# A change to a kernel

A Trainium2 kernel in raw Bass. Each change is traced through the code before it is run; then its result is given, and at the end why.

## The inputs

From the reference program:

~~~python
kernel_name = 'mk_conv_attn_hybrid_d2_conv_nchw256_r2_80fec1'
~~~

The reference program's inputs, by name, type and shape:

~~~text
x: float32 [8, 128, 32, 32]
L0_conv_ln_w: float32 [128]
L0_conv_ln_b: float32 [128]
L0_conv_in_proj_w: float32 [584, 128]
L0_conv_conv_w: float32 [320, 1, 3, 3]
L0_conv_conv_b: float32 [320]
L0_conv_A_log: float32 [8]
L0_conv_D: float32 [8]
L0_conv_dt_bias: float32 [8]
L0_conv_rms_w: float32 [256]
L0_conv_out_proj_w: float32 [128, 256]
L1_attn_Wk: float32 [1024, 128]
L1_attn_Wq: float32 [1024, 128]
L1_attn_Wv: float32 [1024, 128]
L1_attn_Wu: float32 [128, 1024]
L1_attn_bu: float32 [128]
L1_ffn_router_w: float32 [8, 128]
L1_ffn_w1: float32 [8, 341, 128]
L1_ffn_w2: float32 [8, 128, 341]
L1_ffn_w3: float32 [8, 341, 128]
~~~

## The kernel

This version passes the check below. Parts that the changes do not touch are left out, as marked.

~~~python
from contextlib import ExitStack
import concourse.bass as bass
from concourse import mybir
P = 128
HALF = 512
NH = 8
HD = 32
DI = NH * HD
NS = 32
TAPS = 3
NEG = -1.0e30
EPS = 1e-5
# ... lines 13 to 18 left out
def hybrid_kernel(nc, x, ln_w, ln_b, in_w, conv_w, conv_b, A_log, D, dt_bias, rms_w, out_w,
# ... lines 20 to 22 left out
    NC = L // P
    NT = B * NC
    E, HF, _ = w1.shape
    RH = HH // 2
    CB = 2 * NS
# ... lines 28 to 31 left out
    with ctx:
# ... lines 33 to 36 left out
        psum = ctx.enter_context(nc.psum_tensor("psum", [P, 8 * HALF], F32))
        bank = [psum[:, i * HALF:(i + 1) * HALF] for i in range(8)]
        def psum_pair(i, width):
            return psum[:, i * HALF:i * HALF + width]
        ident = sb("ident", [P, P])
# ... lines 42 to 82 left out
        with scan:
# ... lines 84 to 88 left out
            G = NT
# ... lines 90 to 115 left out
            BC = sb1("BC", [NS, 2, 2, L])
            zs = sb1("zs", [P, NC, DI])
            thz = sb1("thz", [P, 2 * DI])
# ... lines 119 to 132 left out
            tok = sb1("tok", [P, 4, DI + NS])
            Ldec = sb1("Ldec", [P, 2, NH, P])
            edec = sb1("edec", [NS, 2, NC * NH])
            totals = sb1("totals", [NS, NC * NH])
            ones_col = sb1("ones_col", [P, 1])
            xdt = sb1("xdt", [P, 2, DI])
# ... lines 139 to 142 left out
            Xd = sb1("Xd", [P, 2, DI])
            S = sb1("S", [NS, 2, DI])
            faded = sb1("faded", [NS, DI])
            y1 = sb1("y1", [P, 4, DI])
            ysq = sb1("ysq", [P, DI])
# ... lines 148 to 157 left out
            out_nat = acc[:, 1, 0:DI]
            names = """x_in stx_ready mvx_ready vx_ready rstd_ready xt_ready tb_ready xn_ready proj_ready pad_copied
                zproj_ready z_tanh zs_ready dtproj_ready dtabs_ready dte_ready dtln_ready dA_ready acs_ready nacs_ready eacs_ready
                conv_done tap_scaled tap_added th_made th_ready xs_ready thc_made thc_ready bcs_ready bc_ready resid_T resid_ready
                tok_ready tok_copied seg_ready decay_ready gl_ready xd_ready xdt_ready st_ready state_ready y_ready y_drained
                to_end_ready shift_ready yg_ready ssq_ready ms_ready rs_ready b6_ready yT_copied t_ready t_drained mv_ready ve_ready rs2_ready lnx_ready
                xnT_copied dve_step pool_step pad_zero s_faded edec_ready sums_apart chooser""".split()
            s = {n: scan_sems.enter_context(nc.semaphore(n)) for n in names}
            def need(engine, name, count):
                if count > 0:
                    engine.wait_ge(s[name], count)
            T9 = TAPS * TAPS
            FIRST = 2 - 2 * NC
            LAST = G + 7
            def front(step):
                return step // NC + 1, step // NC + 2, step % NC
            def has(n):
                return 0 <= n < B
            with nc.Block() as block:
                @block.sync
                def _(sp):
# ... lines 179 to 204 left out
                    sp.wait_ge(s["y_ready"], (B - 1) * NC)
# ... lines 206 to 208 left out
                def _(pool):
                    g_ = nc.gpsimd
                    g_.memset(ident[:, :], 1.0).then_inc(s["pool_step"], 1)
# ... lines 212 to 220 left out
                    for m in (ident, ident_bf):
# ... lines 222 to 237 left out
                    def deviation(n):
                        pool.wait_ge(s["mvx_ready"], 2 * (n + 1))
                        need(pool, "xt_ready", 2 * n)
                        g_.tensor_tensor(rstd[:, :], mvx[:, :, 1], epst[:, 0:1].to_broadcast([P, NC]), ALU.add).then_inc(s["vx_ready"], 1)
# ... lines 242 to 247 left out
                    def fade(g):
# ... lines 249 to 251 left out
                        pool.wait_ge(s["state_ready"], g)
                        g_.tensor_tensor(faded[:, :].rearrange("p (h d) -> p h d", d=HD),
                                         S[:, g % 2, :].rearrange("p (h d) -> p h d", d=HD),
                                         edec[:, (g // NC) % 2, g % NC * NH:(g % NC + 1) * NH].unsqueeze(2).to_broadcast([NS, NH, HD]), ALU.mult).then_inc(s["s_faded"], 1)
                    def add_taps(n, taps):
                        for tap in taps:
# ... lines 258 to 260 left out
                            if tap == 1:
                                need(pool, "bcs_ready", n)
                                g_.tensor_tensor(accC[:, :], tapC[:, 0, :], tapC[:, 1, :], ALU.add).then_inc(s["tap_added"], 2)
                            else:
                                pool.wait_ge(s["tap_added"], n * T9 + tap)
                                g_.tensor_tensor(accC[:, :], accC[:, :], tapC[:, tap % 3, :], ALU.add).then_inc(s["tap_added"], 1)
                    def silu_x(n, m):
                        pool.wait_ge(s["th_ready"], 2 * n + m + 1)
                        need(pool, "y_ready", (n - 1) * NC)
# ... lines 270 to 280 left out
                    def chunk_in(g):
                        n, c = g // NC, g % NC
                        pool.wait_ge(s["tok_copied"], g + 1)
                        need(pool, "y_ready", g - 1)
                        need(pool, "xd_ready", g - 1)
                        xs3 = tok[:, g % 4, 0:DI].rearrange("p (h d) -> p h d", d=HD)
# ... lines 287 to 289 left out
                    def chunk_end(g):
                        pool.wait_ge(s["to_end_ready"], g + 1)
                        pool.wait_ge(s["xdt_ready"], g + 1)
                        need(pool, "st_ready", g - 1)
                        g_.tensor_tensor(Xd[:, g % 2, :].rearrange("p (h d) -> p h d", d=HD),
# ... lines 295 to 301 left out
                    def chunk_rs(g):
                        pool.wait_ge(s["ssq_ready"], g + 1)
                        need(pool, "t_drained", g - 3)
                        g_.tensor_tensor(rs[:, g % 4:g % 4 + 1], ssq[:, g % 4:g % 4 + 1], epst[:, :], ALU.add).then_inc(s["ms_ready"], 1)
                        pool.wait_ge(s["ms_ready"], g + 1)
                        g_.tensor_tensor(rs[:, g % 4:g % 4 + 1], rs[:, g % 4:g % 4 + 1], mhalf[:, :], ALU.pow).then_inc(s["rs_ready"], 1)
                    def chunk_rs2(g):
                        pool.wait_ge(s["mv_ready"], g + 1)
                        need(pool, "lnx_ready", g - 3)
                        g_.tensor_tensor(rs2[:, g % 4:g % 4 + 1], mv[:, g % 4, 1:2], epst[:, :], ALU.add).then_inc(s["ve_ready"], 1)
# ... lines 312 to 314 left out
                    for step in range(FIRST, LAST):
                        n, nn, j = front(step)
                        if 0 <= step - 3 < G:
                            chunk_rs(step - 3)
                        if 0 <= step - 1 < G:
                            chunk_end(step - 1)
                        if 0 <= step < G:
                            chunk_in(step)
                        if 0 <= step - 2 < G:
                            chunk_gate(step - 2)
                        if 0 <= step - 1 < G:
                            fade(step - 1)
                        if 0 <= step - 4 < G:
                            chunk_rs2(step - 4)
                        if has(n):
# ... lines 330 to 337 left out
                        if has(nn) and j == 5:
                            deviation(nn)
                @block.tensor
                def _(pe):
# ... lines 342 to 344 left out
                    for j in range(5):
# ... lines 346 to 348 left out
                        t.transpose(bank[j % 2][:, 0:n], in_nat[0:n, j, :], ident[0:n, 0:n]).then_inc(setup_T, 1)
                    for j in range(2):
                        pe.wait_ge(setup_copied, 4 + j)
                        t.transpose(bank[(5 + j) % 2][:, 0:P], out_nat[:, j * P:(j + 1) * P], ident[:, :]).then_inc(setup_T, 1)
# ... lines 353 to 359 left out
                    def turn_back(n, hf):
                        spare_free("xn_ready", 2 * n + hf + 1)
                        pe.wait_ge(s["xt_ready"], 2 * n + hf + 1)
                        for j in range(4):
                            last = t.transpose(spare[:, j * P:(j + 1) * P], xt[:, 4 * hf + j, :], ident[:, :])
                        last.then_inc(s["tb_ready"], 1)
                    def residual(n, hf):
                        spare_free("resid_ready", 2 * n + hf + 1)
                        pe.wait_ge(s["x_in"], 16 * (n + 1))
                        for j in range(4):
                            c = 4 * hf + j
                            last = t.transpose(spare[:, j * P:(j + 1) * P], x_in_sb[:, c * P:(c + 1) * P], ident[:, :])
                        last.then_inc(s["resid_T"], 1)
                    def project(n, u):
# ... lines 374 to 377 left out
                        t.matmul(spare[0:w, :], inT[:, DI + m * P:DI + m * P + w], xn[:, n % 2, hf * HALF:(hf + 1) * HALF],
                                 start=True, stop=True).then_inc(s["proj_ready"], 1)
                    def project_dt(n):
                        need(pe, "state_ready", states[0])
                        need(pe, "nacs_ready", n)
                        pe.wait_ge(s["xn_ready"], 2 * (n + 1))
                        for c in range(NC):
                            last = t.matmul(bank[5][:, DI + c * NH:DI + (c + 1) * NH], xn[:, n % 2, c * P:(c + 1) * P], inT[:, 576:584],
                                            start=True, stop=True)
                        last.then_inc(s["dtproj_ready"], 1)
                    def cumulate(n):
                        need(pe, "state_ready", states[0])
                        pe.wait_ge(s["dA_ready"], n + 1)
                        t.matmul(bank[5][:, DI:DI + NC * NH], upto[:, :], dA[:, n % 2, 0:NC * NH], start=True, stop=True)
                        t.matmul(bank[5][0:NS, DI + NC * NH:DI + 2 * NC * NH], ones_col[:, 0:1].to_broadcast([P, NS]), dA[:, n % 2, 0:NC * NH],
                                 start=True, stop=True)
                        t.matmul(bank[5][:, 384:512], dA[:, n % 2, :], upto[:, :], start=True, stop=True).then_inc(s["acs_ready"], 1)
                    def project_z(n, u):
                        spare_free("zs_ready", 4 * n + u + 1)
                        pe.wait_ge(s["xn_ready"], 2 * (n + 1))
                        for k in range(2):
                            c = 2 * u + k
                            last = t.matmul(spare[:, k * DI:(k + 1) * DI], xn[:, n % 2, c * P:(c + 1) * P], inT[:, 0:DI],
# ... lines 401 to 403 left out
                    def chunk_in(g):
                        n, c = g // NC, g % NC
                        sl = slice(c * P, (c + 1) * P)
                        pb = bank[g % 2]
                        if c == 0:
                            pe.wait_ge(s["xs_ready"], 2 * (n + 1))
                            pe.wait_ge(s["bc_ready"], 4 * (n + 1))
                        need(pe, "gl_ready", g - 1)
                        for m in range(2):
                            t.transpose(pb[:, m * P:(m + 1) * P], xsC[:, n % 2, m, sl], ident[:, :])
                        t.transpose(pb[:, DI:DI + NS], BC[:, n % 2, 0, sl], ident[0:NS, 0:NS])
                        t.matmul(pb[:, 384:512], BC[:, n % 2, 0, sl], BC[:, n % 2, 1, sl], start=True, stop=True).then_inc(s["tok_ready"], 1)
                    def chunk_seg(g):
                        n, c = g // NC, g % NC
                        if c == 0:
                            pe.wait_ge(s["sums_apart"], n + 1)
                        need(pe, "decay_ready", g)
                        for j in range(2):
                            seg = bank[2 + j][:, :].rearrange("p (h q) -> p h q", q=P)
                            t.matmul(seg, ident_bf[:, :], mask_after[:, :].unsqueeze(1).to_broadcast([P, 4, P]), start=True, stop=False)
                            t.matmul(seg, halves[:, n % 2, :], minus_one[:, c, 4 * j:4 * j + 4].unsqueeze(2).to_broadcast([P, 4, P]),
                                     start=False, stop=False)
                            last = t.matmul(seg, group_ones[:, 2 * c + j:2 * c + j + 1].to_broadcast([P, P]), apart[:, n % 2, :, :], start=False, stop=True)
                        last.then_inc(s["seg_ready"], 1)
                    def chunk_turn(step):
                        need(pe, "yT_copied", min(step - 3, G))
                        need(pe, "xnT_copied", min(step - 6, G))
                        need(pe, "t_drained", min(step - 3, G))
                        if 0 <= step - 3 < G:
                            g = step - 3
                            pe.wait_ge(s["yg_ready"], g + 1)
                            for j in range(2):
                                last = t.transpose(bank[6][:, j * P:(j + 1) * P], y1[:, g % 4, j * P:(j + 1) * P], ident[:, :])
                        if 0 <= step - 6 < G:
                            g = step - 6
                            pe.wait_ge(s["lnx_ready"], g + 1)
                            last = t.transpose(bank[6][:, 256:384], xnt[:, g % 2, :], ident[:, :])
                        last.then_inc(s["b6_ready"], 1)
                    def chunk_out(g):
                        pe.wait_ge(s["yT_copied"], g + 1)
                        need(pe, "xnT_copied", g - 2)
                        for j in range(2):
                            last = t.matmul(bank[6][:, 384:512], yT[:, g % 2, j, :], outT[:, j, :], start=(j == 0), stop=(j == 1))
                        last.then_inc(s["t_ready"], 1)
                    def chunk_y(g):
                        n, c = g // NC, g % NC
                        sl = slice(c * P, (c + 1) * P)
                        pe.wait_ge(s["xd_ready"], g + 1)
                        need(pe, "state_ready", g)
# ... lines 453 to 460 stand in the diff
                        for h in range(NH):
                            if h % 4 == 0:
                                m = h // 4
                                t.matmul(bank[4][:, DI + m * P:DI + (m + 1) * P], xsC[:, n % 2, m, sl], skip_w[:, m, :], start=True, stop=False)
                            last = t.matmul(bank[4][:, DI + h * HD:DI + (h + 1) * HD], Ldec[:, g % 2, h, :],
                                            xdt[:, g % 2, h * HD:(h + 1) * HD], start=False, stop=(h % 4 == 3))
                        if c:
                            last = t.matmul(bank[4][:, 0:DI], BC[:, n % 2, 1, sl], S[:, g % 2, :], start=True, stop=True)
                        last.then_inc(s["y_ready"], 1)
                    small_drained = [None, 0]
                    for step in range(FIRST, LAST):
                        n, nn, j = front(step)
                        if 0 <= step < G:
                            chunk_in(step)
                        if 3 <= step < G + 6:
                            chunk_turn(step)
                        if 0 <= step < G:
                            chunk_seg(step)
                        if has(n):
                            if j == 0:
                                project(n, 2)
                            if j == 1:
                                project(n, 4)
                            if j == 4:
                                project_z(n, 0)
                            if j == 5:
                                project_z(n, 1)
                        if has(n - 1) and j == 3:
                            project_z(n - 1, 2)
                        if has(nn):
                            if j == 2:
                                residual(nn, 0)
                            if j == 6:
                                turn_back(nn, 0)
                            if j == 7:
                                project(nn, 0)
                        if 0 <= step - 3 < G:
                            chunk_out(step - 3)
                        small = None
                        if has(n):
                            if j == 0:
                                project_dt(n)
                                small = ("dtabs_ready", n + 1)
                            if j == 3:
                                cumulate(n)
                                small = ("nacs_ready", n + 1)
                        if 0 <= step - 1 < G:
                            chunk_y(step - 1)
                        if small:
                            small_drained[:] = small
                        if has(n):
# ... lines 512 to 515 left out
                        if has(n - 1) and j == 3:
                            project_z(n - 1, 3)
                        if has(nn):
                            if j == 2:
                                residual(nn, 1)
                            if j == 6:
                                turn_back(nn, 1)
                            if j == 7:
                                project(nn, 1)
                @block.scalar
                def _(act):
                    a_ = nc.scalar
                    act.wait_ge(consts_in, 16 * N_CONST)
                    a_.activation(aexp[:, :], alog[:, :], ACT.Exp).then_inc(a_exp, 1)
# ... lines 530 to 533 left out
                    def turned_back(n, hf):
                        act.wait_ge(s["tb_ready"], 2 * n + hf + 1)
                        need(act, "zproj_ready", 4 * (n - 1))
                        a_.activation(xn[:, n % 2, hf * HALF:(hf + 1) * HALF], spare, ACT.Identity, scale=lnw[:, 0:1], bias=lnb[:, 0:1]
                                      ).then_inc(s["xn_ready"], 1)
                    def normalise(n, hf):
                        act.wait_ge(s["shift_ready"], n + 1)
                        need(act, "tb_ready", 2 * (n - 1) + hf + 1)
                        for c in range(4 * hf, 4 * hf + 4):
                            last = a_.activation(xt[:, c, :], t_all[:, n * NC + c, :], ACT.Identity, scale=rstd[:, c:c + 1],
                                                 bias=shift[:, c:c + 1])
                        last.then_inc(s["xt_ready"], 1)
                    def residual(n, hf):
                        act.wait_ge(s["resid_T"], 2 * n + hf + 1)
                        a_.activation(t_all[:, n * NC + 4 * hf:n * NC + 4 * hf + 4, :].rearrange("p a q -> p (a q)"), spare, ACT.Copy
                                      ).then_inc(s["resid_ready"], 1)
                    def pad_copy(n, u):
                        m, hf = u // 2, u % 2
                        act.wait_ge(s["proj_ready"], 6 * n + u + 1)
                        if m < 2:
                            if hf == 0:
                                need(act, "conv_done", 2 * (n - 1) + m + 1)
                            a_.activation(pad[:, m, 0:(HH + 2) * PITCH].rearrange("p (h w) -> p h w", w=PITCH)
                                          [:, 1 + hf * RH:1 + (hf + 1) * RH, 1:1 + WW],
                                          spare.rearrange("p (h w) -> p h w", w=WW), ACT.Copy).then_inc(s["pad_copied"], 1)
                        else:
# ... lines 560 to 563 left out
                            a_.activation(padC3[(1 - hf) * CB:(2 - hf) * CB, (RH + 1) * hf:(RH + 1) * hf + 1, 1:1 + WW],
                                          rows_[:, edge:edge + 1, :], ACT.Copy)
                            a_.activation(padC3[hf * CB:(hf + 1) * CB, 1:1 + RH, 1:1 + WW], rows_, ACT.Copy
                                          ).then_inc(s["pad_copied"], 1)
                    def weigh(n, taps):
                        for tap in taps:
                            r, c0 = tap // TAPS, tap % TAPS
                            win = padC[:, r * PITCH + c0:r * PITCH + c0 + WINC]
                            if tap == 0:
                                act.wait_ge(s["pad_copied"], 6 * (n + 1))
                                need(act, "tap_added", n * T9)
                                a_.activation(tapC[:, 0, :], win, ACT.Identity, scale=cw[:, 2, 0:1], bias=cb[:, 2:3]
                                              ).then_inc(s["tap_scaled"], 1)
                            else:
                                need(act, "tap_added", n * T9 + max(tap - 2, 0))
                                a_.activation(tapC[:, tap % 3, :], win, ACT.Copy, scale=cw[:, 2, tap:tap + 1]
                                              ).then_inc(s["tap_scaled"], 1)
                    def tanh_x(n, m):
                        act.wait_ge(s["conv_done"], 2 * n + m + 1)
                        need(act, "xs_ready", 2 * n + m)
                        a_.activation(th[:, :].rearrange("p (h w) -> p h w", w=WW),
                                      acc[:, m, :].rearrange("p (h w) -> p h w", w=PITCH)[:, :, 0:WW], ACT.Tanh
                                      ).then_inc(s["th_made"], 1)
                        act.wait_ge(s["th_made"], 2 * n + m + 1)
                        a_.activation(th[:, :], th[:, :], ACT.Identity, bias=1.0).then_inc(s["th_ready"], 1)
                    def tanh_bc(n):
                        act.wait_ge(s["tap_added"], T9 * (n + 1))
                        need(act, "bcs_ready", n)
                        a_.activation(thC[:, :].rearrange("p (h w) -> p h w", w=WW),
                                      accC[:, :].rearrange("p (h w) -> p h w", w=PITCH)[:, :, 0:WW], ACT.Tanh
                                      ).then_inc(s["thc_made"], 1)
                        act.wait_ge(s["thc_made"], n + 1)
                        a_.activation(thC[:, :], thC[:, :], ACT.Identity, bias=1.0).then_inc(s["thc_ready"], 1)
                    def spread_bc(n):
                        act.wait_ge(s["bcs_ready"], n + 1)
                        need(act, "y_ready", (n - 1) * NC)
                        for half in range(2):
                            for k in range(2):
                                a_.activation(BC[:, n % 2, k, half * HALF:(half + 1) * HALF],
                                              bcs[half * CB + k * NS:half * CB + (k + 1) * NS, :], ACT.Copy).then_inc(s["bc_ready"], 1)
                    def soft_plus(n):
                        act.wait_ge(s["dtabs_ready"], n + 1)
                        a_.activation(dte[:, :], dta[:, :], ACT.Exp, scale=-1.0).then_inc(s["dte_ready"], 1)
                        act.wait_ge(s["dte_ready"], n + 1)
                        need(act, "dA_ready", n)
                        a_.activation(dtl[:, :], dte[:, :], ACT.Ln, bias=1.0).then_inc(s["dtln_ready"], 1)
                    def decay_in(n):
                        act.wait_ge(s["nacs_ready"], n + 1)
                        need(act, "y_drained", (n - 1) * NC)
                        a_.activation(eAcs[:, n % 2, :], nAcs[:, n % 2, :], ACT.Exp, scale=-1.0).then_inc(s["eacs_ready"], 1)
                        need(act, "s_faded", (n - 1) * (NC - 1))
                        a_.activation(edec[:, n % 2, :], totals[:, :], ACT.Exp).then_inc(s["edec_ready"], 1)
                    def tanh_z(n, u):
                        act.wait_ge(s["zproj_ready"], 4 * n + u + 1)
                        need(act, "zs_ready", 4 * n + u)
                        a_.activation(thz[:, :], spare, ACT.Tanh).then_inc(s["z_tanh"], 1)
                    def chunk_in(g):
                        act.wait_ge(s["tok_ready"], g + 1)
                        need(act, "st_ready", g - 3)
                        need(act, "xdt_ready", g - 3)
                        a_.activation(tok[:, g % 4, :], bank[g % 2][:, 0:DI + NS], ACT.Copy).then_inc(s["tok_copied"], 1)
                    def chunk_decay(g):
                        n, c = g // NC, g % NC
                        act.wait_ge(s["seg_ready"], g + 1)
                        need(act, "y_ready", g - 1)
                        for j in range(2):
# ... lines 630 to 635 stand in the diff
                        need(act, "ssq_ready", g)
                        a_.activation(ysq[:, :], y1[:, g % 4, :], ACT.Square, scale=DI ** -0.5, accum_out=ssq[:, g % 4:g % 4 + 1]
                                      ).then_inc(s["ssq_ready"], 1)
                    def chunk_out(step):
                        act.wait_ge(s["b6_ready"], step - 2)
                        if 0 <= step - 3 < G:
                            g = step - 3
                            need(act, "t_ready", g - 1)
                            a_.activation(yT[:, g % 2, :, :], bank[6][:, 0:256].rearrange("p (j q) -> p j q", q=P), ACT.Copy
                                          ).then_inc(s["yT_copied"], 1)
                        if 0 <= step - 6 < G:
                            g = step - 6
                            a_.activation(xT_all[:, g, :], bank[6][:, 256:384], ACT.Copy).then_inc(s["xnT_copied"], 1)
                    WEIGH = {2: range(0, 3), 3: range(3, 6), 4: range(6, 9)}
                    for step in range(FIRST, LAST):
# ... lines 651 to 656 stand in the diff
                            chunk_decay(step)
                        if has(n):
                            if j == 0:
                                pad_copy(n, 2)
                            if j == 1:
                                pad_copy(n, 4)
                            if j == 4:
                                tanh_z(n, 0)
                            if j == 5:
                                tanh_z(n, 1)
                        if has(n - 1) and j == 3:
                            tanh_z(n - 1, 2)
                        if has(nn):
                            if j == 2:
                                residual(nn, 0)
                            if j == 6:
                                normalise(nn, 0)
                                normalise(nn, 1)
                                turned_back(nn, 0)
                        if has(n):
                            if j == 1:
                                soft_plus(n)
                            if j == 4:
                                decay_in(n)
                            if j in WEIGH:
                                weigh(n, WEIGH[j])
                            if j == 4:
                                tanh_x(n, 0)
                            if j == 5:
                                tanh_bc(n)
                            if j == 6:
                                tanh_x(n, 1)
                            if j == 7:
                                spread_bc(n)
                        if has(nn) and j == 7:
                            pad_copy(nn, 0)
                        if 0 <= step - 2 < G:
                            chunk_sq(step - 2)
                        if has(n):
                            if j == 0:
                                pad_copy(n, 3)
                            if j == 1:
                                pad_copy(n, 5)
                        if has(n - 1) and j == 3:
                            tanh_z(n - 1, 3)
                        if has(nn):
                            if j == 2:
                                residual(nn, 1)
                            if j == 6:
                                turned_back(nn, 1)
                            if j == 7:
                                pad_copy(nn, 1)
                @block.vector
                def _(dve):
# ... lines 711 to 728 left out
                    link(v.tensor_reduce(of_four[:, :], ident[:, :].rearrange("p (c h) -> p h c", h=4), AX, ALU.add))
                    link(v.tensor_reduce(of_group[:, :], ident[:, :].rearrange("p (c h) -> p c h", h=4), AX, ALU.add))
                    link(v.tensor_tensor(group_ones[:, :], of_group[:, 0:2 * NC], of_group[:, 2 * NC:4 * NC], ALU.add))
# ... lines 732 to 735 left out
                    for m in range(2):
                        link(v.tensor_tensor(skip_w[:, m, :].rearrange("p (h d) -> p h d", d=HD), ident[:, :].rearrange("p (h d) -> p h d", d=HD),
# ... lines 738 to 754 left out
                    def step_sizes(n):
                        dve.wait_ge(s["dtproj_ready"], n + 1)
                        need(dve, "dte_ready", n)
                        link(v.tensor_tensor(dtr[:, :].rearrange("p (c h) -> p c h", h=NH),
                                             bank[5][:, DI:DI + NC * NH].rearrange("p (c h) -> p c h", h=NH),
                                             dtb[:, :].unsqueeze(1).to_broadcast([P, NC, NH]), ALU.add))
                        v.scalar_tensor_tensor(dta[:, :], dtr[:, :], -1.0, dtr[:, :], ALU.mult, ALU.max
                                               ).then_inc(s["dtabs_ready"], 1)
                    def decays(n):
                        dve.wait_ge(s["dtln_ready"], n + 1)
                        need(dve, "xdt_ready", (n - 1) * NC)
                        link(v.scalar_tensor_tensor(dt[:, n % 2, :], dtr[:, :], 0.0, dtl[:, :], ALU.max, ALU.add))
                        need(dve, "acs_ready", n - 1)
                        v.tensor_tensor(dA[:, n % 2, :].rearrange("p (k c h) -> p k c h", c=NC, h=NH),
                                        dt[:, n % 2, :].rearrange("p (c h) -> p c h", h=NH).unsqueeze(1).to_broadcast([P, 2, NC, NH]),
                                        aneg[:, :].unsqueeze(1).unsqueeze(1).to_broadcast([P, 2, NC, NH]), ALU.mult
                                        ).then_inc(s["dA_ready"], 1)
                    def cumulated(n):
                        dve.wait_ge(s["acs_ready"], n + 1)
                        need(dve, "decay_ready", (n - 1) * NC)
                        need(dve, "eacs_ready", n - 1)
                        need(dve, "seg_ready", (n - 1) * NC)
                        link(v.tensor_copy(halves[:, n % 2, :], bank[5][:, 384:512]))
                        v.tensor_tensor(halves[64:P, n % 2, :], bank[5][64:P, 384:512], halves[64:P, n % 2, :].bitcast(F32), ALU.subtract)
                        need(dve, "edec_ready", n)
                        v.tensor_copy(totals[:, :], bank[5][0:NS, DI + NC * NH:DI + 2 * NC * NH])
                        v.tensor_scalar(nAcs[:, n % 2, :], bank[5][:, DI:DI + NC * NH], -1.0, None, ALU.mult).then_inc(s["nacs_ready"], 1)
                    def sums_apart(n):
                        dve.wait_ge(s["nacs_ready"], n + 1)
                        need(dve, "seg_ready", (n - 1) * NC)
                        v.tensor_tensor(apart[:, n % 2, :, :], halves[:, n % 2, :].bitcast(F32).unsqueeze(1).to_broadcast([P, 4, P]),
                                        of_four[:, :].unsqueeze(2).to_broadcast([P, 4, P]), ALU.mult).then_inc(s["sums_apart"], 1)
                    def gate_z(n, u):
                        dve.wait_ge(s["z_tanh"], 4 * n + u + 1)
                        need(dve, "yg_ready", (n - 1) * NC + 2 * u + 2)
                        v.scalar_tensor_tensor(zs[:, 2 * u:2 * u + 2, :].rearrange("p a d -> p (a d)"), thz[:, :], 1.0, spare,
                                               ALU.add, ALU.mult).then_inc(s["zs_ready"], 1)
                    def conv(n, m, taps):
                        dst = acc[:, m, :]
                        for tap in taps:
                            r, c0 = tap // TAPS, tap % TAPS
                            win = pad[:, m, r * PITCH + c0:r * PITCH + c0 + WIN]
                            if tap == 0:
                                dve.wait_ge(s["pad_copied"], 6 * n + 2 * m + 2)
                                need(dve, "xs_ready", 2 * (n - 1) + m + 1)
                                ins = v.tensor_scalar(dst, win, cw[:, m, 0:1], cb[:, m:m + 1], ALU.mult, ALU.add)
                            else:
                                ins = v.scalar_tensor_tensor(dst, win, cw[:, m, tap:tap + 1], dst, ALU.mult, ALU.add)
                            if tap < T9 - 1:
                                link(ins)
                            else:
                                ins.then_inc(s["conv_done"], 1)
                    def chunk_in(g):
                        dve.wait_ge(s["decay_ready"], g + 1)
                        dve.wait_ge(s["tok_ready"], g + 1)
                        need(dve, "xd_ready", g - 3)
                        v.tensor_copy(to_end[:, g % 4, :], Ldec[:, g % 2, :, P - 1]).then_inc(s["to_end_ready"], 1)
                        dve.wait_ge(s["to_end_ready"], g + 1)
                        v.tensor_tensor(Ldec[:, g % 2, :, :], Ldec[:, g % 2, :, :],
                                        bank[g % 2][:, 384:512].unsqueeze(1).to_broadcast([P, NH, P]), ALU.mult
# ... lines 815 to 827 stand in the diff
                            link(v.tensor_tensor(y1[:, g % 4, :].rearrange("p (h d) -> p h d", d=HD),
                                                 bank[4][:, 0:DI].rearrange("p (h d) -> p h d", d=HD),
# ... lines 830 to 837 stand in the diff
                        dve.wait_ge(s["rs_ready"], g + 1)
                        if c % 4 == 0:
                            dve.wait_ge(s["resid_ready"], 2 * n + c // 4 + 1)
                        v.scalar_tensor_tensor(t_all[:, g, :], bank[6][:, 384:512], rs[:, g % 4:g % 4 + 1], t_all[:, g, :], ALU.mult, ALU.add
                                               ).then_inc(s["t_drained"], 1)
                        dve.wait_ge(s["t_drained"], g + 1)
                        link(v.bn_stats(st6[:, :], t_all[:, g, :]))
                        need(dve, "rs2_ready", g - 3)
                        v.bn_aggr(mv[:, g % 4, :], st6[:, :]).then_inc(s["mv_ready"], 1)
                    def chunk_lnx(g):
                        dve.wait_ge(s["rs2_ready"], g + 1)
                        if g == 0:
                            dve.wait_ge(s["pad_zero"], 3)
                        need(dve, "b6_ready", g + 2)
                        v.tensor_scalar(xnt[:, g % 2, 1:P], t_all[:, g, 1:P], mv[:, g % 4, 0:1], rs2[:, g % 4:g % 4 + 1], ALU.subtract, ALU.mult
                                        ).then_inc(s["lnx_ready"], 1)
                    TAPS_AT = {0: ((0, range(0, 4)),), 1: ((0, range(4, 8)),), 2: ((0, range(8, 9)), (1, range(0, 3))),
                               3: ((1, range(3, 5)),), 4: ((1, range(5, 7)),), 5: ((1, range(7, 9)),)}
                    for step in range(FIRST, LAST):
                        n, nn, j = front(step)
                        if 0 <= step - 4 < G:
                            chunk_t(step - 4)
                        if 0 <= step - 2 < G:
                            chunk_y(step - 2)
                        if has(n - 1) and j == 4:
                            gate_z(n - 1, 3)
                        if has(n):
                            if j == 1:
                                step_sizes(n)
                            if j == 4:
                                cumulated(n)
                        if has(n):
                            if j in TAPS_AT:
                                for m, taps in TAPS_AT[j]:
                                    conv(n, m, taps)
                            if j == 2:
                                decays(n)
                        if 0 <= step < G:
                            chunk_in(step)
                        if 0 <= step - 5 < G:
                            chunk_lnx(step - 5)
                        if has(n) and j == 6:
                            sums_apart(n)
                        if has(n - 1) and j == 3:
                            gate_z(n - 1, 2)
                        if has(n):
                            if j == 4:
                                gate_z(n, 0)
                            if j == 5:
                                gate_z(n, 1)
                        if has(nn):
                            if j == 4:
                                statistics(nn, 0)
                            if j == 5:
                                statistics(nn, 1)
        with ExitStack() as attn:
# ... lines 894 to 1031 left out
            with nc.Block() as block:
# ... lines 1033 to 1069 left out
                def _(pool):
# ... lines 1071 to 1077 left out
                    def deviations(b):
# ... lines 1079 to 1081 left out
                        g_.tensor_tensor(rsb[:, :], mvb[:, :, 1], epst2[:, 0:1].to_broadcast([P, NC]), ALU.add).then_inc(r["veb_ready"], 1)
# ... lines 1083 to 1125 left out
                def _(pe):
# ... lines 1127 to 1132 left out
                    for h in range(NH):
                        if h >= 2:
                            pe.wait_ge(a["w_copied"], h - 1)
                        t.transpose(bank[h % 2][:, 0:P], wu[:, h * P:(h + 1) * P], ident[:, :]).then_inc(a["w_filled"], 1)
# ... lines 1137 to 1144 left out
                    t.transpose(bank[0][:, 0:E], router_nat[:, :], ident[0:E, 0:E]).then_inc(r["routerT_ready"], 1)
# ... lines 1146 to 1156 left out
                    def tokens(b, half):
                        to = side_bank(a["xtok_ready"], 2 * b + half + 1)
                        for j in range(NH1):
                            last = t.transpose(to[:, j * P:(j + 1) * P], xT_all[:, b * NC + half * NH1 + j, :], ident[:, :])
# ... lines 1161 to 1207 left out
                    def turn_rows(b, half):
                        to = side_bank(r["x2s_ready"], 2 * b + half + 1)
                        pe.wait_ge(r["x2_ready"], b * NC + (half + 1) * NH1)
                        for j in range(NH1):
                            last = t.transpose(to[:, j * P:(j + 1) * P], rows[:, 0, half * NH1 + j, 0:P], ident[:, :])
# ... lines 1213 to 1231 left out
                    def turn_weights(e, k):
                        to = side_bank(r["wT_split"], 2 * e + k + 1) if k < 2 else side_bank(r["wT_high"], 3 * e + 3)
                        pe.wait_ge(r["wn_in"], 80 * (e + 1))
                        for f, (f0, n) in enumerate(FCH):
                            if k < 2:
                                last = t.transpose(to[:, f0:f0 + n], (w1n, w3n)[k][0:n, f, :], ident[0:n, 0:n])
                            else:
                                last = t.transpose(to[0:n, f * P:(f + 1) * P], w2n[:, f0:f0 + n], ident[:, :])
# ... lines 1240 to 1266 left out
                def _(act):
# ... lines 1268 to 1277 left out
                    def copy_u(g, half):
                        act.wait_ge(a["attended"], g * NP + (NP if half else NH1))
                        need2(act, "out_ready", 4 * (g - 1) + 2 * half + 2)
                        s_.activation(u_sb[:, half, :], bank[4 + half][:, :], ACT.Copy).then_inc(a["u_copied"], 1)
                    def high_query(g, half):
# ... lines 1283 to 1285 left out
                        s_.activation(qT[:, g % 2, 0, cols], SIDE["queries", g, half][:, :], ACT.Copy).then_inc(a["q_high"], 1)
                    def copy_rows(b, half):
# ... lines 1288 to 1290 left out
                        s_.activation(x2s[:, half, :, :], SIDE["rows", b, half].rearrange("p (j q) -> p j q", q=P), ACT.Copy
                                      ).then_inc(r["x2s_ready"], 1)
                    def second_copy(b):
# ... lines 1294 to 1296 left out
                        s_.activation(rows[:, 1, :, 0:P], rows[:, 0, :, 0:P], ACT.Copy).then_inc(r["second_rows"], 1)
# ... lines 1298 to 1300 left out
                    def high_weights(e, k):
# ... lines 1302 to 1307 left out
                        if k < 2:
                            s_.activation(wT[:, 2 * k * HF:(2 * k + 1) * HF], source[:, 0:HF], ACT.Copy).then_inc(r["wT_high"], 1)
                        else:
                            low_ = 4 * HF
                            s_.activation(wT[:, low_:low_ + (NF - 1) * P].bitcast(F32), source[:, 0:(NF - 1) * P], ACT.Copy)
                            s_.activation(wT[0:LASTF, low_ + (NF - 1) * P:low_ + NF * P].bitcast(F32),
                                          source[0:LASTF, (NF - 1) * P:NF * P], ACT.Copy).then_inc(r["wT_high"], 1)
                    def high_tokens(b, half):
                        act.wait_ge(a["xtok_filled"], 2 * b + half + 1)
                        need2(act, "attended", (b - 1) * NH * NP)
                        s_.activation(x_tok[:, b % 2, 0, half * NH1:(half + 1) * NH1, :],
                                      SIDE["tokens", b, half].rearrange("p (k q) -> p k q", q=P), ACT.Copy).then_inc(a["xtok_high"], 1)
# ... lines 1320 to 1345 left out
                def _(dve):
# ... lines 1347 to 1367 left out
                    v.tensor_scalar(vu_w[:, :, P:P + 1], ident[:, 0:1].unsqueeze(1).to_broadcast([P, NH, 1]), -1.0, None, ALU.mult)
# ... lines 1369 to 1394 left out
                    def find_peak(g, m_):
# ... lines 1396 to 1403 left out
                        if diag:
                            need2(dve, "peak_found", g * NP + m_)
                            v.tensor_tensor_reduce(out=masked[:, 0:n], in0=bank[3][:, 0:n], in1=ahead_wide[:, HALF - n:HALF], scale=1.0,
                                                   scalar=NEG, op0=ALU.add, op1=ALU.max, accum_out=to).then_inc(a["peak_found"], 1)
# ... lines 1408 to 1412 left out
                    def mask_diag(T):
                        dve.wait_ge(a["scores_ready"], T + 1)
                        v.tensor_tensor(bank[T % RS][:, 0:P], bank[T % RS][:, 0:P], mask_after[:, :], ALU.add).then_inc(a["diag_masked"], 1)
# ... lines 1416 to 1421 left out
                    def add_output(g, half, pair):
# ... lines 1423 to 1429 left out
                        for j in range(2):
# ... lines 1431 to 1433 left out
                            last = v.scalar_tensor_tensor(tile, source[:, j, 0:P], rinv[:, n % 2, j:j + 1], tile, ALU.mult, ALU.add)
# ... lines 1435 to 1488 left out
                    def shares(b):
                        dve.wait_ge(r["expo_ready"], b + 1)
                        step(v.tensor_reduce(den[:, :], expo[:, :, :], AX, ALU.add))
                        step(v.reciprocal(den[:, :], den[:, :]))
                        step(v.tensor_tensor(probs[:, :, :], expo[:, :, :], wide(den[:, :]), ALU.mult))
                    def without_first(b):
                        step(v.scalar_tensor_tensor(probs[:, :, :], first[:, :, :], -2.0, probs[:, :, :], ALU.mult, ALU.add))
                    def chosen_two(b):
                        if b:
                            dve.wait_ge(r["rank_ready"], b)
                        v.tensor_tensor(both[:, :].rearrange("p (c e) -> p c e", e=E), first[:, :, :], second[:, :, :], ALU.add
                                        ).then_inc(r["both_ready"], 1)
                    def gates(b):
                        step(v.tensor_tensor(den[:, :], best[:, :], best2[:, :], ALU.add))
                        step(v.tensor_scalar(den[:, :], den[:, :], 1e-9, None, ALU.add))
# ... lines 1504 to 1506 left out
                    def ranks(b):
                        dve.wait_ge(r["rank_ready"], b + 1)
                        dve.wait_ge(r["both_ready"], b + 1)
                        v.tensor_tensor(spot[:, :, :], SIDE["rank", b][:, 0:NC * E].rearrange("p (c e) -> p c e", e=E), regions, ALU.add
                                        ).then_inc(r["rank_drained"], 1)
                    def slots(b):
# ... lines 1513 to 1515 left out
                        step(v.tensor_reduce(slot_f[:, :], picked[:, :, :, :].rearrange("p k c e -> p (k c) e"), AX, ALU.add))
                    def counts(b):
                        v.tensor_copy(slot[:, :, :].rearrange("p k c -> p (k c)"), slot_f[:, :]).then_inc(r["slots_ready"], 1)
                        step(v.tensor_reduce(fresh[:, :], both[:, :].rearrange("p (c e) -> p e c", e=E), AX, ALU.add))
                        v.tensor_tensor(before[:, 1 - b % 2, :], before[:, b % 2, :], fresh[:, :], ALU.add).then_inc(r["before_ready"], 1)
# ... lines 1521 to 1592 left out
                    step(v.tensor_reduce(ngroups[:, :], full[:, :, :], AX, ALU.add))
                    step(v.tensor_copy(upto_e[:, :], ngroups[:, :]))
                    for e in range(1, E):
                        step(v.tensor_tensor(upto_e[:, e:e + 1], upto_e[:, e:e + 1], upto_e[:, e - 1:e], ALU.add))
                    step(v.tensor_scalar(skip[:, :], ngroups[:, :], -float(GS), float(NTOK), ALU.mult, ALU.add))
# ... lines 1598 to 1600 left out
                    step(v.tensor_reduce(row_f[:, :], leap[:, :, :], AX, ALU.add))
                    step(v.scalar_tensor_tensor(row_f[:, :], groups_f, float(GS), row_f[:, :], ALU.mult, ALU.add))
                    step(v.tensor_reduce(exp_f[:, :], passed[:, :, :], AX, ALU.add))
# ... lines 1604 to 1607 left out
        with ExitStack() as moe:
# ... lines 1609 to 1624 left out
            with nc.Block() as block:
# ... lines 1626 to 1660 left out
                def _(pe):
# ... lines 1662 to 1666 left out
                    def turn(g):
# ... lines 1668 to 1670 left out
                        for j in range(4):
                            last = t.transpose(bank[6 + g % 2][:, j * P:(j + 1) * P], xg[:, g % NX, j, 0:P], ident[:, :])
# ... lines 1673 to 1711 left out
                def _(act):
                    a_ = nc.scalar
                    def high(g):
# ... lines 1715 to 1717 left out
                        a_.activation(xhi[:, g % 2, :], bank[6 + g % 2][:, :], ACT.Copy).then_inc(m["x_high"], 1)
                    def silu(g, f):
# ... lines 1720 to 1724 left out
                        a_.activation(act1[0:n, u % 2, :], bank[u % 2][0:n, :], ACT.Silu).then_inc(m["silu_ready"], 1)
# ... lines 1726 to 1765 left out
        with ExitStack() as fin:
# ... lines 1767 to 1772 left out
            with nc.Block() as block:
# ... lines 1774 to 1785 left out
                def _(pe):
                    for b in range(B):
                        pe.wait_ge(f["summed"], b + 1)
                        for hf in range(2):
                            if b >= 2:
                                pe.wait_ge(f["drained_vector"] if hf else f["drained_scalar"], b - 1)
                            for j in range(4):
                                last = nc.tensor.transpose(bank[2 * (b % 2) + hf][:, j * P:(j + 1) * P], t_all[:, b * NC + 4 * hf + j, :], ident[:, :])
                            last.then_inc(f["turned"], 1)
                @block.scalar
                def _(act):
                    for b in range(B):
# ... lines 1798 to 1800 left out
                        nc.scalar.activation(o_st[:, b % 2, 0:HALF], bank[2 * (b % 2)][:, :], ACT.Copy).then_inc(f["drained_scalar"], 1)
# ... lines 1802 to 1805 left out
                def _(dve):
                    v = nc.vector
                    def add(b):
                        tiles = t_all[:, b * NC:(b + 1) * NC, :]
                        dve.wait_ge(y_in[b % NY], 16 * (b // NY + 1))
                        v.tensor_tensor(tiles, tiles, y2[:, b % NY, :, 0:P], ALU.add).then_inc(f["summed_one"], 1)
                        dve.wait_ge(f["summed_one"], b + 1)
                        v.tensor_tensor(tiles, tiles, y2[:, b % NY, :, P:2 * P], ALU.add).then_inc(f["summed"], 1)
# ... lines 1814 to 1818 left out
                    for b in range(B):
                        add(b)
# ... lines 1821 to 1842 left out
~~~

## The check

Each version is built for the chip and then run in the instruction-level simulator with its race detector on. The run must end, and the outputs must be finite and agree with the reference within bounds. A version can fail by a data race, a semaphore race, a deadlock, NaN or inf, wrong values, a read of memory that it has not written, or a refusal by the build. The simulator fills memory that was never written with NaN and refuses most reads of bytes that still belong to an earlier tile.

## Change 1, to the kernel above

~~~diff
--- before.py
+++ after.py
@@ -453,8 +453,11 @@
                         if small_drained[0]:
                             pe.wait_ge(s[small_drained[0]], small_drained[1])
                         states[0] = g + 1
-                        t.matmul(bank[5][0:NS, 0:DI], tok[:, g % 4, DI:DI + NS], Xd[:, g % 2, :], start=True, stop=True
-                                 ).then_inc(s["st_ready"], 1)
+                        last = t.matmul(bank[5][0:NS, 0:DI], tok[:, g % 4, DI:DI + NS], Xd[:, g % 2, :], start=True, stop=(c == 0))
+                        if c:
+                            pe.wait_ge(s["s_faded"], g - g // NC)
+                            last = t.matmul(bank[5][0:NS, 0:DI], ident[0:NS, 0:NS], faded[:, :], start=False, stop=True)
+                        last.then_inc(s["st_ready"], 1)
                         need(pe, "y_drained", g)
                         pe.wait_ge(s["gl_ready"], g + 1)
                         pe.wait_ge(s["xdt_ready"], g + 1)
@@ -630,6 +633,14 @@
                             last = a_.activation(Ldec[:, g % 2, 4 * j:4 * j + 4, :],
                                                  bank[2 + j][:, :].rearrange("p (h q) -> p h q", q=P), ACT.Exp)
                         last.then_inc(s["decay_ready"], 1)
+                    def state(g):
+                        act.wait_ge(s["st_ready"], g + 1)
+                        n, nn, j = front(g + 1)
+                        if has(n) and j in (0, 3):
+                            act.wait_ge(s["nacs_ready" if j else "dtabs_ready"], n + 1)
+                        need(act, "y_ready", g)
+                        need(act, "s_faded", g - g // NC)
+                        a_.activation(S[:, (g + 1) % 2, :], bank[5][0:NS, 0:DI], ACT.Copy).then_inc(s["state_ready"], 1)
                     def chunk_sq(g):
                         act.wait_ge(s["yg_ready"], g + 1)
                         need(act, "ms_ready", g - 3)
@@ -651,6 +662,8 @@
                         n, nn, j = front(step)
                         if 0 <= step < G:
                             chunk_in(step)
+                        if 0 <= step - 2 < G:
+                            state(step - 2)
                         if 3 <= step < G + 6:
                             chunk_out(step)
                         if 0 <= step < G:
@@ -815,13 +828,11 @@
                                         ).then_inc(s["gl_ready"], 1)
                     def chunk_y(g):
                         n, c = g // NC, g % NC
-                        dve.wait_ge(s["st_ready"], g + 1)
                         dve.wait_ge(s["y_ready"], g + 1)
                         need(dve, "b6_ready", g - 3)
                         need(dve, "ssq_ready", g - 3)
                         if c == 0:
                             v.tensor_copy(y1[:, g % 4, :], bank[4][:, DI:2 * DI]).then_inc(s["y_drained"], 1)
-                            v.tensor_copy(S[:, (g + 1) % 2, :], bank[5][0:NS, 0:DI]).then_inc(s["state_ready"], 1)
                         else:
                             if c == 1:
                                 dve.wait_ge(s["eacs_ready"], n + 1)
@@ -830,8 +841,6 @@
                                                  eAcs[:, n % 2, c * NH:(c + 1) * NH].unsqueeze(2).to_broadcast([P, NH, HD]), ALU.mult))
                             v.tensor_tensor(y1[:, g % 4, :], y1[:, g % 4, :], bank[4][:, DI:2 * DI], ALU.add
                                             ).then_inc(s["y_drained"], 1)
-                            dve.wait_ge(s["s_faded"], g - g // NC)
-                            v.tensor_tensor(S[:, (g + 1) % 2, :], faded[:, :], bank[5][0:NS, 0:DI], ALU.add).then_inc(s["state_ready"], 1)
                     def chunk_t(g):
                         n, c = g // NC, g % NC
                         dve.wait_ge(s["t_ready"], g + 1)
~~~

### Trace

1. The diff, hunk by hunk.
- PE `chunk_y`: the state matmul into `bank[5][0:NS, 0:DI]` stays open when `c` is nonzero. A wait on `s_faded` and a second matmul `ident[0:NS, 0:NS]` by `faded` follow. `st_ready` moves to the last of the two.
- ScalarE: a new `state(g)` copies bank 5 into `S[:, (g + 1) % 2, :]` and increments `state_ready`. It waits on `st_ready`, sometimes `nacs_ready` or `dtabs_ready`, then `y_ready` and `s_faded`.
- ScalarE loop: `state(step - 2)` runs after `chunk_in(step)` and before `chunk_out(step)`.
- VectorE `chunk_y`: the `st_ready` wait, the copy to `S`, the `s_faded` wait and the add to `S` are removed.

2. Operands of the new matmul. `faded` and `ident` are [32, 256] and [32, 32] slices, both on partitions 0 to 31, and the output is 32 partitions by 256 fp32, half a bank. `faded`, `S`, `tok`, `Xd` and `ident` are all made without a dtype argument, and `S` already serves as a moving operand against `BC`. `ident` is already the identity operand of transposes. The product is `faded` itself, so the sum is the one VectorE formed.

3. Does the accumulation hold? The first matmul has `start=True`, the second `start=False`, and only `pe.wait_ge(s["s_faded"], ...)` stands between them. No other PE write to bank 5 lies between. The Trainium skill's PSUM page says that the start flag clears the bits of the whole bank on the quadrants written, and data stays; so the dt columns at `DI:` keep their values, and the columns 0:256 accumulate. At `c == 0`, `stop=(c == 0)` closes the single matmul.

4. Count of `s_faded`. `g - g // NC` with NC = 8 gives 1 at g=1, 7 at g=7, 7 at g=8 and 8 at g=9. That is the number of chunks with nonzero c up to g. The guard in lines 249 to 251 is not shown, but the removed VectorE wait used this same target, and `decay_in` counts `(n - 1) * (NC - 1)` per the same scheme.

5. Is `faded` overwritten while PE reads it? `fade(g)` has `pool.wait_ge(s["state_ready"], g)`. That is met by `state(g-1)`, which first waits `st_ready` g, incremented by the matmul that read `faded` for g-1. For a chunk with c = 0 nothing reads it. The chain is complete.

6. Is `S` safe? `state(g)` writes slot (g+1)%2, also slot (g-1)%2.
- Its last PE reader is `chunk_y(g-1)`: `need(act, "y_ready", g)` covers it.
- Its last GpSimd reader is `fade(g-1)`: `need(act, "s_faded", g - g // NC)` covers it, g=8 asking for 7, which includes `fade(7)`.
- The next readers, `chunk_y(g+1)` and `fade(g+1)`, wait on `state_ready` g+1.

7. Bank 5 collisions. ScalarE is a new reader there, and VectorE still reads the bank in `step_sizes` (from `project_dt`) and `cumulated`. Can the two reads coincide?
- PE issues `project_dt` at j=0 and `cumulate` at j=3 of step t, both after `need(pe, "state_ready", states[0])`. At step t `states[0]` is t-1, so the read of `state(t-2)` is over before the small result exists.
- The following state is `chunk_y(t-1)`, read by `state(t-1)`. There `front(g + 1)` is `front(t)`, so j in (0, 3) matches exactly, and ScalarE waits for `dtabs_ready` or `nacs_ready` n+1. Both are incremented after VectorE's last bank 5 read of that group.
- At t=0, no `chunk_y(-1)` exists; `chunk_y(0)` at step 1 waits on `small_drained`, `dtabs_ready` 2.

8. Can VectorE read bank 5 while PE writes the state in step t? The removed `st_ready` wait used to precede `step_sizes`. VectorE at step t+1 runs `chunk_y(t-1)` first, and `dve.wait_ge(s["y_ready"], g + 1)` remains. `y_ready` is on a matmul issued after both state matmuls, and the tensor-engine page says that matmuls start and complete in program order. So the state write has ended before the small read.

9. Can PE write bank 5 under ScalarE's read? Line 452, `need(pe, "state_ready", g)`, precedes the next state matmul, and `project_dt` and `cumulate` have the wait of step 7. ScalarE's read ends at that increment.

10. Removed waits. `y1` reuse is still held by `b6_ready` and `ssq_ready`, and bank 4 reuse by `need(pe, "y_drained", g)`. `state_ready` no longer implies VectorE's `y_drained` of the same chunk, but PE has its own `y_drained` wait. Printed users need nothing further from it. Waits in `chunk_gate` and the SP block are left out.

11. Deadlock: PE now blocks in step g+1 on `fade(g)`. GpSimd's step g+1 runs `chunk_rs(g-2)`, `chunk_end(g)`, `chunk_in(g+1)`, `chunk_gate(g-1)`, then `fade(g)`.
- `chunk_in(g+1)` needs `tok_copied` g+2: PE's `chunk_in(g+1)` precedes `chunk_y(g)`, and ScalarE's copy precedes its `state`. It also needs `y_ready` g, from PE's step g.
- `chunk_end(g)` needs `to_end_ready` g+1, from VectorE's step g.
- `chunk_gate(g-1)` consumes the output of VectorE's `chunk_y(g-1)`, which needs `y_ready` g only.
- `fade(g)` needs `state_ready` g, that is `state(g-1)` in ScalarE's step g+1, needing `st_ready` g from PE's step g.
None of these needs PE's `chunk_y(g)`.

12. Does `state(g-1)` wait on something behind itself? With front(g) at j=0 it waits for `step_sizes` in VectorE's step g+1, behind `chunk_t(g-3)` and `chunk_y(g-1)`. `chunk_t(g-3)` needs `t_ready` g-2, from PE's step g, and `rs_ready` g-2, from GpSimd's step g. At j=3, `cumulated` also follows `gate_z(n-1, 3)`, whose `z_tanh` ScalarE gave at the end of step g; `acs_ready` comes from PE's step g after `state(g-2)`. All lie earlier in ScalarE's queue.

13. Spare-bank traffic: at j=4 PE's `project_z(n, 0)` precedes `chunk_y` and follows the spare bank's preceding reader, `gate_z(n-1, 3)`; VectorE reaches that after `chunk_y(step - 2)`, fed by the preceding PE step. GpSimd's tail of step g is fed by ScalarE's step g, which waits on PE work of step g, at worst after `chunk_y(g-1)`, whose `fade(g-1)` precedes that tail. The order stays acyclic on the printed lines.

14. Ends. `state(G-1)` runs at step G+1, below LAST = G+7; there `front(G)` gives n = B+1 and `has(n)` is false. g=0 asks for no fade and no `y_ready`. `state_ready` still has one incrementing engine.

15. Weighing: no printed line leads to a race, a cycle or a wrong sum. The riskiest new access is ScalarE's read of bank 5 beside VectorE's reads of the small columns; `act.wait_ge(s["nacs_ready" if j else "dtabs_ready"], n + 1)` closes it on one side and `need(pe, "state_ready", states[0])` on the other. The version is expected to pass.

Verdict before the run: it passes the check (chance of passing: 88 in 100).

### Result

The version passed the check. It also gave the right result on a Trainium2 chip.

## Why change 1 passed

A near version failed with a data race:

~~~text
PsumBankConflict: PSUM bank conflict (core 0): Activation READ(psum) and the earlier DVE READ(psum) both use PSUM bank 5, partitions 0-31, and nothing orders them: the earlier instruction is DVE instruction #115 and engine Activation is only synchronized with DVE instructions through #108.
Prior Instruction I-7634 : DVE TensorCopy wait:S[acs_ready]>=2 out=[dt.float32r@halves_set+128:[[256, 128], [1, 128]]] in=[dt.float32@psum_set+2944:[[4096, 128], [1, 128]]]  update:S[dve_step]++1
[cut]
~~~

From that version to this one:

~~~diff
--- before.py
+++ after.py
@@ -636,4 +636,7 @@
                     def state(g):
                         act.wait_ge(s["st_ready"], g + 1)
+                        n, nn, j = front(g + 1)
+                        if has(n) and j in (0, 3):
+                            act.wait_ge(s["nacs_ready" if j else "dtabs_ready"], n + 1)
                         need(act, "y_ready", g)
                         need(act, "s_faded", g - g // NC)
~~~

The weak place is bank 5. The change makes ScalarE read it in `state(g)`, while VectorE still reads its small columns in `step_sizes` and `cumulated`. The PSUM page states the deciding rule: two engines must not use one bank and quadrant at once, two reads included.

The near version lacked only `act.wait_ge(s["nacs_ready" if j else "dtabs_ready"], n + 1)` and its guard. Its message names VectorE's TensorCopy behind `acs_ready` >= 2. That is `halves` for n = 1, read at offset 2944 = 5 × 512 + 384. The printed part of the message does not name the ScalarE instruction. It is likely `state(2)`: `cumulate(1)` runs in step 3, and `chunk_y(2)` follows it there.

With the wait, `state(2)` holds for `nacs_ready` 2, which the last bank 5 read of `cumulated(1)` increments. In general `state(t-1)` runs `front(t)`, so j = 0 and j = 3 pick exactly the steps in which PE issued a small product. In the other direction, `need(pe, "state_ready", states[0])` keeps that product behind the previous state read. VectorE's `y_ready` wait puts its small reads after the state matmuls.

The trace in hindsight. The forecast was right. Step 7 decided it: it matches the wait to `front(t)` and closes both directions, and the near version's conflict is the one that it rules out.

Step 11 is false where it says "needs `y_ready` g only". VectorE's `chunk_y(g-1)` also needs `b6_ready` g-4 and `ssq_ready` g-4, and `eacs_ready` n+1 when c is 1. These come from earlier steps, so the conclusion stands.

Step 4 rests on the guard of `fade`, step 11 on the body of `chunk_gate` and step 13 on `spare_free`, all left out. The clean run settles those doubts about deadlock for the checked input; the correct chip result also bears out the accumulation of step 3.

To carry over. When a PSUM read moves to another engine, list every other read of that bank and quadrant, even at disjoint columns. Check that a semaphore orders each pair in both directions, in exactly the steps where the bank is shared.
